# Pacing of the region-padding DMAs on the sync queue, and their order relative to the byte-row loads

A Trainium2 kernel in raw Bass, reviewed for correctness before it was run.

## The reference

~~~python
import numpy as np
import jax
import jax.numpy as jnp
def _softmax(x, axis=-1):
    return jax.nn.softmax(x, axis=axis)
def _gelu(x):
    return jax.nn.gelu(x, approximate=True)
def _silu(x):
    return jax.nn.silu(x)
def _sigmoid(x):
    return jax.nn.sigmoid(x)
def _layernorm(x, axis=-1, eps=1e-05):
    m = jnp.mean(x, axis=axis, keepdims=True)
    v = jnp.var(x, axis=axis, keepdims=True)
    return (x - m) / jnp.sqrt(v + eps)
def _scatter_add(tgt, idx, src, axis=0):
    return tgt.at[idx].add(src)
def _segment_sum(src, seg, n):
    return jax.ops.segment_sum(src, seg, n)
kernel_name = 'mk_lm_tower_d1_tok_ids512_r4_e95f8c'
def setup_inputs(seed: int=0):
    np.random.seed(seed)
    _w = jnp.asarray
    def _rec_inputs():
        import jax
        import jax.numpy as jnp
        _rk = jax.random.key(seed)
        x = jax.random.randint(jax.random.fold_in(_rk, 1), (32, 512), 0, 64, jnp.int32)
        return x
    x = _rec_inputs()
    def _L0_tok_setup():
        import jax, jax.numpy as jnp
        import numpy as np
        B, S, H = (8, 2048, 128)
        VOCAB = 25000
        NGRAM_NS = (3, 4, 5, 6, 7, 8)
        def _ngram_hash(bytes_seq, n, vocab):
            b, s = bytes_seq.shape
            L = s - n + 1
            ngrams = jnp.stack([bytes_seq[:, j:j + L] for j in range(n)], axis=-1)
            weights = jnp.power(jnp.float32(256.0), jnp.arange(n, dtype=jnp.float32))
            hash_values = jnp.sum(ngrams.astype(jnp.float32) * weights, axis=-1)
            return (hash_values % vocab).astype(jnp.int32)
        key = jax.random.key(seed)
        ks = jax.random.split(key, 6)
        bytes_input = jax.random.randint(ks[0], (B, S), 0, 64, dtype=jnp.int32)
        byte_emb = jax.random.normal(ks[1], (64, H), dtype=jnp.float32) * 0.02
        ngram_emb = jax.random.normal(ks[2], (6, VOCAB, H), dtype=jnp.float32) * 0.02
        ngram_gates = jnp.ones((6,), dtype=jnp.float32)
        lim = 1.0 / np.sqrt(2 * H)
        W_enc = jax.random.uniform(ks[3], (H, 2 * H), dtype=jnp.float32, minval=-lim, maxval=lim)
        b_enc = jax.random.uniform(ks[4], (H,), dtype=jnp.float32, minval=-lim, maxval=lim)
        return {'bytes_input': bytes_input, 'byte_emb': byte_emb, 'ngram_emb': ngram_emb, 'ngram_gates': ngram_gates, 'W_enc': W_enc, 'b_enc': b_enc}
    _L0_tok_all = _L0_tok_setup()
    _L0_tok_in = {k: v for k, v in _L0_tok_all.items() if k in ('byte_emb', 'ngram_emb', 'ngram_gates', 'W_enc', 'b_enc')}
    del _L0_tok_all
    def _L0_attn_setup():
        import jax, jax.numpy as jnp
        import numpy as np
        H, HEADS, LAYERS = (128, 4, 3)
        HD = H // HEADS
        FFN = 4 * H
        B, S = (4, 512)
        EPS = 1e-05
        SCALE_BASE = 512.0
        GAMMAS = (1.0 - np.exp(np.linspace(np.log(1.0 / 32.0), np.log(1.0 / 512.0), HEADS))).astype(np.float32)
        def _xpos(x, downscale):
            L, d = (x.shape[-2], x.shape[-1])
            half = d // 2
            s = (jnp.arange(half, dtype=jnp.float32) + 0.4 * d) / (1.4 * d)
            pos = jnp.arange(L, dtype=jnp.float32)
            scale = s[None, :] ** (pos[:, None] / SCALE_BASE)
            inv_freq = 1.0 / 10000.0 ** (jnp.arange(half, dtype=jnp.float32) / half)
            ang = pos[:, None] * inv_freq[None, :]
            if downscale:
                scale = 1.0 / scale
            sin_s = jnp.repeat(jnp.sin(ang) * scale, 2, axis=-1)
            cos_s = jnp.repeat(jnp.cos(ang) * scale, 2, axis=-1)
            x1, x2 = (x[..., 0::2], x[..., 1::2])
            rot = jnp.stack([-x2, x1], axis=-1).reshape(x.shape)
            return x * cos_s + rot * sin_s
        def _layernorm(x, w, b):
            m = x.mean(-1, keepdims=True)
            v = ((x - m) ** 2).mean(-1, keepdims=True)
            return (x - m) / jnp.sqrt(v + EPS) * w + b
        def _decay_mask(L):
            n = jnp.arange(L)
            nm = n[:, None] - n[None, :]
            g = jnp.asarray(GAMMAS)
            return jnp.where((nm >= 0)[None], g[:, None, None] ** jnp.maximum(nm, 0)[None], 0.0)
        def _msr(X, WQ, WK, WV, WG, WO, gnw, gnb, D):
            Q = _xpos(jnp.einsum('bsh,nhd->bnsd', X, WQ), False)
            K = _xpos(jnp.einsum('bsh,nhd->bnsd', X, WK), True)
            V = jnp.einsum('bsh,nhd->bnsd', X, WV)
            A = jnp.einsum('bnsd,bntd->bnst', Q, K) * D[None]
            Y = jnp.einsum('bnst,bntd->bnsd', A, V)
            Y = jnp.transpose(Y, (0, 2, 1, 3))
            m = Y.mean(-1, keepdims=True)
            v = ((Y - m) ** 2).mean(-1, keepdims=True)
            Yn = ((Y - m) / jnp.sqrt(v + EPS)).reshape(X.shape[0], X.shape[1], H) * gnw + gnb
            G = X @ WG
            return G * jax.nn.sigmoid(G) * Yn @ WO
        def _reference_tuple_inner(X, WQ, WK, WV, WG, WO, gn_w, gn_b, ln1_w, ln1_b, ln2_w, ln2_b, ffn_w1, ffn_b1, ffn_w2, ffn_b2):
            D = _decay_mask(X.shape[1])
            for l in range(LAYERS):
                Y = _msr(_layernorm(X, ln1_w[l], ln1_b[l]), WQ[l], WK[l], WV[l], WG[l], WO[l], gn_w[l], gn_b[l], D) + X
                Hn = _layernorm(Y, ln2_w[l], ln2_b[l])
                X = jax.nn.gelu(Hn @ ffn_w1[l] + ffn_b1[l], approximate=False) @ ffn_w2[l] + ffn_b2[l] + Y
            return (X, jnp.einsum('bsh,bth->bst', X, X))
        key = jax.random.key(seed)
        ks = jax.random.split(key, 10)
        rn = lambda k, shape, sc: jax.random.normal(k, shape, jnp.float32) * sc
        return {'X': rn(ks[0], (B, S, H), 1.0), 'WQ': rn(ks[1], (LAYERS, HEADS, H, HD), 1.0 / H), 'WK': rn(ks[2], (LAYERS, HEADS, H, HD), 1.0 / H), 'WV': rn(ks[3], (LAYERS, HEADS, H, HD), 1.0 / H), 'WG': rn(ks[4], (LAYERS, H, H), 1.0 / H), 'WO': rn(ks[5], (LAYERS, H, H), 1.0 / H), 'gn_w': jnp.ones((LAYERS, H), jnp.float32), 'gn_b': jnp.zeros((LAYERS, H), jnp.float32), 'ln1_w': jnp.ones((LAYERS, H), jnp.float32), 'ln1_b': jnp.zeros((LAYERS, H), jnp.float32), 'ln2_w': jnp.ones((LAYERS, H), jnp.float32), 'ln2_b': jnp.zeros((LAYERS, H), jnp.float32), 'ffn_w1': rn(ks[6], (LAYERS, H, FFN), (2.0 / (H + FFN)) ** 0.5), 'ffn_b1': jnp.zeros((LAYERS, FFN), jnp.float32), 'ffn_w2': rn(ks[7], (LAYERS, FFN, H), (2.0 / (H + FFN)) ** 0.5), 'ffn_b2': jnp.zeros((LAYERS, H), jnp.float32)}
    _L0_attn_all = _L0_attn_setup()
    _L0_attn_in = {k: v for k, v in _L0_attn_all.items() if k in ('WQ', 'WK', 'WV', 'WG', 'WO', 'gn_w', 'gn_b', 'ln1_w', 'ln1_b', 'ln2_w', 'ln2_b', 'ffn_w1', 'ffn_b1', 'ffn_w2', 'ffn_b2')}
    del _L0_attn_all
    def _L0_ffn_setup():
        import jax, jax.numpy as jnp
        import numpy as np
        B, N, D, E = (8, 2048, 128, 8)
        H = 2 * D
        key = jax.random.key(seed)
        ks = jax.random.split(key, 7)
        s = 0.02
        return {'x': jax.random.normal(ks[0], (B, N, D), dtype=jnp.float32), 'W1': jax.random.normal(ks[1], (E, D, H), dtype=jnp.float32) * s, 'b1': jnp.zeros((E, H), dtype=jnp.float32), 'W2': jax.random.normal(ks[2], (E, H, D), dtype=jnp.float32) * s, 'b2': jnp.zeros((E, D), dtype=jnp.float32), 'Wg': jax.random.normal(ks[3], (D, E), dtype=jnp.float32) * s, 'bg': jnp.zeros((E,), dtype=jnp.float32)}
    _L0_ffn_all = _L0_ffn_setup()
    _L0_ffn_in = {k: v for k, v in _L0_ffn_all.items() if k in ('W1', 'b1', 'W2', 'b2', 'Wg', 'bg')}
    del _L0_ffn_all
    return {'x': x, 'L0_tok_byte_emb': _L0_tok_in['byte_emb'], 'L0_tok_ngram_emb': _L0_tok_in['ngram_emb'], 'L0_tok_ngram_gates': _L0_tok_in['ngram_gates'], 'L0_tok_W_enc': _L0_tok_in['W_enc'], 'L0_tok_b_enc': _L0_tok_in['b_enc'], 'L0_attn_WQ': _L0_attn_in['WQ'], 'L0_attn_WK': _L0_attn_in['WK'], 'L0_attn_WV': _L0_attn_in['WV'], 'L0_attn_WG': _L0_attn_in['WG'], 'L0_attn_WO': _L0_attn_in['WO'], 'L0_attn_gn_w': _L0_attn_in['gn_w'], 'L0_attn_gn_b': _L0_attn_in['gn_b'], 'L0_attn_ln1_w': _L0_attn_in['ln1_w'], 'L0_attn_ln1_b': _L0_attn_in['ln1_b'], 'L0_attn_ln2_w': _L0_attn_in['ln2_w'], 'L0_attn_ln2_b': _L0_attn_in['ln2_b'], 'L0_attn_ffn_w1': _L0_attn_in['ffn_w1'], 'L0_attn_ffn_b1': _L0_attn_in['ffn_b1'], 'L0_attn_ffn_w2': _L0_attn_in['ffn_w2'], 'L0_attn_ffn_b2': _L0_attn_in['ffn_b2'], 'L0_ffn_W1': _L0_ffn_in['W1'], 'L0_ffn_b1': _L0_ffn_in['b1'], 'L0_ffn_W2': _L0_ffn_in['W2'], 'L0_ffn_b2': _L0_ffn_in['b2'], 'L0_ffn_Wg': _L0_ffn_in['Wg'], 'L0_ffn_bg': _L0_ffn_in['bg']}
def reference(x, L0_tok_byte_emb, L0_tok_ngram_emb, L0_tok_ngram_gates, L0_tok_W_enc, L0_tok_b_enc, L0_attn_WQ, L0_attn_WK, L0_attn_WV, L0_attn_WG, L0_attn_WO, L0_attn_gn_w, L0_attn_gn_b, L0_attn_ln1_w, L0_attn_ln1_b, L0_attn_ln2_w, L0_attn_ln2_b, L0_attn_ffn_w1, L0_attn_ffn_b1, L0_attn_ffn_w2, L0_attn_ffn_b2, L0_ffn_W1, L0_ffn_b1, L0_ffn_W2, L0_ffn_b2, L0_ffn_Wg, L0_ffn_bg):
    import jax
    import jax.numpy as jnp
    def _L0_tok_ref(bytes_input, byte_emb, ngram_emb, ngram_gates, W_enc, b_enc):
        import jax, jax.numpy as jnp
        import numpy as np
        B, S, H = (8, 2048, 128)
        VOCAB = 25000
        NGRAM_NS = (3, 4, 5, 6, 7, 8)
        def _ngram_hash(bytes_seq, n, vocab):
            b, s = bytes_seq.shape
            L = s - n + 1
            ngrams = jnp.stack([bytes_seq[:, j:j + L] for j in range(n)], axis=-1)
            weights = jnp.power(jnp.float32(256.0), jnp.arange(n, dtype=jnp.float32))
            hash_values = jnp.sum(ngrams.astype(jnp.float32) * weights, axis=-1)
            return (hash_values % vocab).astype(jnp.int32)
        b, s = bytes_input.shape
        byte_embeds = byte_emb[bytes_input]
        acc = jnp.zeros((b, s, H), dtype=byte_embeds.dtype)
        for i, n in enumerate(NGRAM_NS):
            idx = _ngram_hash(bytes_input, n, VOCAB)
            e = ngram_emb[i][idx]
            gate = jax.nn.sigmoid(ngram_gates[i])
            scaled = e / jnp.float32(n) * gate
            acc = acc.at[:, :s - n + 1].add(scaled)
        ngram_mean = acc / jnp.float32(len(NGRAM_NS))
        combined = jnp.concatenate([byte_embeds, ngram_mean], axis=-1)
        encoded = jnp.einsum('bsd,hd->bsh', combined, W_enc) + b_enc
        return encoded
    def _L0_attn_ref(X, WQ, WK, WV, WG, WO, gn_w, gn_b, ln1_w, ln1_b, ln2_w, ln2_b, ffn_w1, ffn_b1, ffn_w2, ffn_b2):
        import jax, jax.numpy as jnp
        import numpy as np
        H, HEADS, LAYERS = (128, 4, 3)
        HD = H // HEADS
        FFN = 4 * H
        B, S = (4, 512)
        EPS = 1e-05
        SCALE_BASE = 512.0
        GAMMAS = (1.0 - np.exp(np.linspace(np.log(1.0 / 32.0), np.log(1.0 / 512.0), HEADS))).astype(np.float32)
        def _xpos(x, downscale):
            L, d = (x.shape[-2], x.shape[-1])
            half = d // 2
            s = (jnp.arange(half, dtype=jnp.float32) + 0.4 * d) / (1.4 * d)
            pos = jnp.arange(L, dtype=jnp.float32)
            scale = s[None, :] ** (pos[:, None] / SCALE_BASE)
            inv_freq = 1.0 / 10000.0 ** (jnp.arange(half, dtype=jnp.float32) / half)
            ang = pos[:, None] * inv_freq[None, :]
            if downscale:
                scale = 1.0 / scale
            sin_s = jnp.repeat(jnp.sin(ang) * scale, 2, axis=-1)
            cos_s = jnp.repeat(jnp.cos(ang) * scale, 2, axis=-1)
            x1, x2 = (x[..., 0::2], x[..., 1::2])
            rot = jnp.stack([-x2, x1], axis=-1).reshape(x.shape)
            return x * cos_s + rot * sin_s
        def _layernorm(x, w, b):
            m = x.mean(-1, keepdims=True)
            v = ((x - m) ** 2).mean(-1, keepdims=True)
            return (x - m) / jnp.sqrt(v + EPS) * w + b
        def _decay_mask(L):
            n = jnp.arange(L)
            nm = n[:, None] - n[None, :]
            g = jnp.asarray(GAMMAS)
            return jnp.where((nm >= 0)[None], g[:, None, None] ** jnp.maximum(nm, 0)[None], 0.0)
        def _msr(X, WQ, WK, WV, WG, WO, gnw, gnb, D):
            Q = _xpos(jnp.einsum('bsh,nhd->bnsd', X, WQ), False)
            K = _xpos(jnp.einsum('bsh,nhd->bnsd', X, WK), True)
            V = jnp.einsum('bsh,nhd->bnsd', X, WV)
            A = jnp.einsum('bnsd,bntd->bnst', Q, K) * D[None]
            Y = jnp.einsum('bnst,bntd->bnsd', A, V)
            Y = jnp.transpose(Y, (0, 2, 1, 3))
            m = Y.mean(-1, keepdims=True)
            v = ((Y - m) ** 2).mean(-1, keepdims=True)
            Yn = ((Y - m) / jnp.sqrt(v + EPS)).reshape(X.shape[0], X.shape[1], H) * gnw + gnb
            G = X @ WG
            return G * jax.nn.sigmoid(G) * Yn @ WO
        def _reference_tuple_inner(X, WQ, WK, WV, WG, WO, gn_w, gn_b, ln1_w, ln1_b, ln2_w, ln2_b, ffn_w1, ffn_b1, ffn_w2, ffn_b2):
            D = _decay_mask(X.shape[1])
            for l in range(LAYERS):
                Y = _msr(_layernorm(X, ln1_w[l], ln1_b[l]), WQ[l], WK[l], WV[l], WG[l], WO[l], gn_w[l], gn_b[l], D) + X
                Hn = _layernorm(Y, ln2_w[l], ln2_b[l])
                X = jax.nn.gelu(Hn @ ffn_w1[l] + ffn_b1[l], approximate=False) @ ffn_w2[l] + ffn_b2[l] + Y
            return (X, jnp.einsum('bsh,bth->bst', X, X))
        return _reference_tuple_inner(X, WQ, WK, WV, WG, WO, gn_w, gn_b, ln1_w, ln1_b, ln2_w, ln2_b, ffn_w1, ffn_b1, ffn_w2, ffn_b2)[0]
    def _L0_ffn_ref(x, W1, b1, W2, b2, Wg, bg):
        import jax, jax.numpy as jnp
        import numpy as np
        B, N, D, E = (8, 2048, 128, 8)
        H = 2 * D
        Bs, Ns, Ds = x.shape
        xf = x.reshape(Bs * Ns, Ds)
        logits = xf @ Wg + bg
        idx = jnp.argmax(logits, axis=-1)
        out = jnp.zeros_like(xf)
        num_experts = W1.shape[0]
        for e in range(num_experts):
            h = jax.nn.relu(xf @ W1[e] + b1[e])
            y = h @ W2[e] + b2[e]
            out = jnp.where((idx == e)[:, None], y, out)
        return out.reshape(Bs, Ns, Ds)
    h = _L0_tok_ref(x, L0_tok_byte_emb, L0_tok_ngram_emb, L0_tok_ngram_gates, L0_tok_W_enc, L0_tok_b_enc)
    h = h + _L0_attn_ref(_layernorm(h, axis=-1), L0_attn_WQ, L0_attn_WK, L0_attn_WV, L0_attn_WG, L0_attn_WO, L0_attn_gn_w, L0_attn_gn_b, L0_attn_ln1_w, L0_attn_ln1_b, L0_attn_ln2_w, L0_attn_ln2_b, L0_attn_ffn_w1, L0_attn_ffn_b1, L0_attn_ffn_w2, L0_attn_ffn_b2)
    h = h + _L0_ffn_ref(_layernorm(h, axis=-1), L0_ffn_W1, L0_ffn_b1, L0_ffn_W2, L0_ffn_b2, L0_ffn_Wg, L0_ffn_bg)
    return h
_drawn_inputs = setup_inputs
def setup_inputs(seed=0):
    import zlib
    import numpy as np
    out = dict(_drawn_inputs(seed))
    spreads = {'L0_tok_ngram_gates': (1.0, 0.6),
     'L0_attn_gn_w': (1.0, 0.6),
     'L0_attn_gn_b': (0.0, 0.8),
     'L0_attn_ln1_w': (1.0, 0.6),
     'L0_attn_ln1_b': (0.0, 0.8),
     'L0_attn_ln2_w': (1.0, 0.2),
     'L0_attn_ln2_b': (0.0, 0.1),
     'L0_attn_ffn_b1': (0.0, 0.1),
     'L0_attn_ffn_b2': (0.0, 0.1),
     'L0_ffn_b1': (0.0, 0.493),
     'L0_ffn_b2': (0.0, 0.1),
     'L0_ffn_bg': (0.0, 0.1)}
    factors = {'L0_tok_ngram_emb': 3.587,
     'L0_attn_WQ': 6.827,
     'L0_attn_WK': 6.734,
     'L0_attn_WV': 6.729,
     'L0_attn_WG': 8.0,
     'L0_attn_WO': 7.866}
    for name, (base, spread) in spreads.items():
        noise = np.random.default_rng([zlib.crc32(name.encode()), seed]).standard_normal(out[name].shape)
        drawn = base * np.exp(spread * noise) if base else spread * noise
        out[name] = jnp.asarray(drawn.astype(out[name].dtype))
    for name, factor in factors.items():
        out[name] = (out[name] * factor).astype(out[name].dtype)
    return out
~~~

## The kernel before

This version passed the check below.

Parts that the change does not touch are left out, as marked.

~~~python
from contextlib import ExitStack
import numpy as np
import concourse.bass as bass
from concourse import mybir
F32 = mybir.dt.float32
BF16 = mybir.dt.bfloat16
I32 = mybir.dt.int32
U32 = mybir.dt.uint32
ALU = mybir.AluOpType
ACT = mybir.ActivationFunctionType
AX_X = mybir.AxisListType.X
P = 128
S = 512
CH = S // P
H = 128
HEADS = 4
HD = H // HEADS
LAYERS = 3
FFN = 512
FB = FFN // P
VOCAB = 64
GRAMS = (3, 4, 5, 6, 7, 8)
NG = len(GRAMS)
HASHES = 25000
E = 8
EH = 256
EB = EH // P
DONE = 1 << 20
LATER_GATHERS = (7.05, 12.5, 21.34, 22.17, 59.24, 65.47, 86.1, 94.55, 101.98, 104.91, 113.22, 119.36)
LAGS = ((0.13, 11.99), (28.45, 40.29))
EARLY = ((-15.83, 3.58), (12.53, 32.61))
CLOSING = ((2.51, 3.01), (1.38, 3.83))
AT = {
# ... lines 34 to 82 left out
    "dve x0": ((54.93,), (62.34,)),
    "dve row": ((3.11,), (3.47,)),
    "dve rn": ((18.94,), (10.8,)),
    "dve pick": ((45.96,), (49.17,)),
# ... lines 87 to 93 left out
TILE = 512
TC = TILE // P
SETS = 4
EPS = 1e-5
ROW = H + 4
NORMS = 2 * LAYERS
OWN = NORMS - 1
APART = 0.35
WIDE = H + 1
LT_COLS = 4 * H + WIDE + FFN + FB * WIDE
EXPERT_COLS = EH + EB * H + EB + H
# ... lines 105 to 110 left out
CONST, CONST_COLS = columns([
    ("cos", CH * 2 * H), ("sin", CH * 2 * H), ("causal", P), ("heads", P), ("eye", P),
    ("before", P), ("gram_scale", NG), ("beyond", 1), ("vocab", 1), ("byte", 1), ("token", CH), ("rank", E),
    ("region", E), ("half", 16), ("tile", 64), ("gram_row", NG),
    ("parity", 2)])
PARAM, PARAM_COLS = columns([
# ... lines 117 to 119 left out
LW, _ = columns([("qk", 2 * H), ("v", H), ("g", H), ("o", WIDE), ("w1", FFN), ("w2", FB * WIDE)])
EW, _ = columns([("w1", EH), ("w2", EB * H), ("b1", EB), ("b2", H)])
def constants(n_tokens):
# ... lines 123 to 132 left out
    sign = np.tile([-1.0, 1.0], half)
# ... lines 134 to 150 left out
    c[:, CONST["rank"]] = E - np.arange(E)
    c[:, CONST["region"]] = np.arange(E) * (n_tokens + TILE)
    c[:, CONST["half"]] = -0.5
    c[:, CONST["tile"]] = np.arange(64)
    c[:, CONST["parity"]] = (i[:, None] // HD) % 2 == np.arange(2)[None, :]
    return c
def tower_program(nc, x, gram_table, layer_w, params, consts, expert_w, out):
    n_tokens = out.shape[0]
    batches = n_tokens // S
    pairs = batches // 2
    rows = n_tokens // P
    region = n_tokens + TILE
    tiles = n_tokens // TILE + E - 1
    tiles += -tiles % SETS
    assert tiles + SETS <= 64
    slots = nc.dram_tensor("routed_rows", (E * region + TILE, ROW), F32, kind="Internal").ap()
    with ExitStack() as ctx:
        def sb(name, shape, dt=F32):
            return ctx.enter_context(nc.sbuf_tensor(name, shape, dt))
        def sem(name):
            return ctx.enter_context(nc.semaphore(name))
# ... lines 172 to 203 left out
        X = two(sb, "X", [P, CH, WIDE + 1])
# ... lines 205 to 216 left out
        qk = two(sb, "qk", [P, CH, 2 * H])
        V = two(sb, "V", [P, CH, H])
        tg = two(sb, "tg", [P, S])
        sw = two(sb, "sw", [P, S])
        qkT = two(sb, "qkT", [P, 2, 2, 2, P])
        kv = two(sb, "kv", [P, CH - 1, H])
        qm = two(sb, "qm", [P, 2, HEADS, 2 * P])
        sq = two(sb, "sq", [P, CH, H])
        ms = two(sb, "ms", [P, CH * HEADS])
        gr = two(sb, "gr", [P, CH * HEADS])
        zp = two(sb, "zp", [P, S])
        hid = two(sb, "hid", [P, 2, FB, 2 * P])
        A = [hid[s][:, :, :, :].rearrange("p h (c x) (y q) -> p h c (x y) q", c=2, q=P) for s in range(2)]
        qk2 = [hid[s][:, :, 0:2, :] for s in range(2)]
        squares = two(sb, "squares", [P, CH, WIDE])
        squares0 = two(sb, "squares0_", [P, CH, WIDE])
        ss = two(sb, "ss", [P, CH])
        rstd = two(sb, "rstd", [P, CH])
        ss0 = two(sb, "ss0", [P, CH])
        rstd0 = two(sb, "rstd0", [P, CH])
        row = two(sb, "row", [P, CH, ROW])
        logit = two(sb, "logit", [P, CH, E])
        top = two(sb, "top", [P, CH])
        picked = two(sb, "picked", [P, CH, E])
        pick_bf = two(sb, "pick_bf", [P, CH, E], BF16)
        place = two(sb, "place", [P, CH, E])
        slot_f = two(sb, "slot_f", [P, CH])
        slot = two(sb, "slot", [P, CH], U32)
        base = sb("base", [P, CH + 1, E])
        def lent(buf, at, shape, dt=F32):
            flat_buf = buf[:, :, :] if len(buf.shape) == 3 else buf[:, :, :, :].rearrange("p a c n -> p (a c) n")
            flat_buf = flat_buf.rearrange("p a n -> p (a n)")
            n = int(np.prod(shape))
            v = flat_buf[:, at:at + n]
            v = v if dt == F32 else v.bitcast(dt)
            return v if len(shape) == 1 else v.rearrange("p (a n) -> p a n", a=shape[0])
        GP = NG * P
        hv = lent(hid[0], 0, [NG, P])
        quot = lent(hid[0], GP, [NG, P])
        lane = lent(hid[0], 2 * GP, [4, P])
        limb = [lent(hid[1], n * GP, [NG, P]) for n in range(2)]
        xf = lent(hid[1], 2 * GP, [P + 8])
        mod_i = [lent(grams[1], n * GP, [NG, P], I32) for n in range(3)]
        quot_i = lent(grams[1], 3 * GP, [NG, P], I32)
        limb_i = lent(qk[0], 0, [NG, P], I32)
        sched = sb("sched", [1, 2, tiles - SETS], I32)
        cnt = sb("cnt", [1, 4, E])
        cnt_i = sb("cnt_i", [1, 2, E], I32)
        cum = sb("cum", [1, E])
        past = lent(squares[0], 0, [tiles - SETS, E])[0:1]
        pastn = lent(squares[1], 0, [tiles - SETS, E])[0:1]
        tiled = sb("tiled", [1, 3, tiles - SETS])
        pad = sb("pad", [P, TC, ROW])
        er = [lent(grams[0], j * TC * ROW, [TC, ROW]) for j in range(SETS)]
        ew = [lent(grams[1], j * EXPERT_COLS, [EXPERT_COLS]) for j in range(SETS)]
        e_id_in = sb("e_id_in", [P, SETS, TC], U32)
        e_id = sb("e_id", [P, SETS, TC], U32)
        exn, exT, ehb, ey = xn + V, xT + zp, sq + [h0[0][0], h0[1][0]], side_n + [h0[0][1], h0[1][1]]
        eh = [hid[j // 2][:, j % 2].rearrange("p (b x) n -> p b (x n)", b=EB) for j in range(SETS)]
        psum = ctx.enter_context(nc.psum_tensor("psum", [P, 8, 512], F32))
        def bank(s, k):
            return psum[:, 4 * s + k, :]
        def chunks(ap):
            return ap.rearrange("p (c n) -> p c n", c=CH)
        s_con, s_par, s_lw, s_x = sem("con_loaded"), sem("par_loaded"), sem("lw_loaded"), sem("x_loaded")
        s_v = sem("vector_steps_done")
        s_pool = sem("gpsimd_steps_done")
        s_p = sem("setup_gpsimd_steps")
        s_gate_t = sem("gate_tanh_ready")
        s_hash_i = sem("hash_sum_ready")
        s_hash_f = sem("setup_vector_steps")
        s_hash_T = sem("setup_tensor_steps")
        waits_passed = sem("waits_passed")
        g_done = halves("grams_gathered")
        x_in = two(sem, "bytes_loaded")
        hot = two(sem, "onehot_ready")
        acc_step = halves("gram_sum_steps")
        accT_p = two(sem, "gram_sum_transposed")
        accT_s = two(sem, "gram_sum_copied")
        h0_p = two(sem, "h0_in_psum")
        h0_s = two(sem, "h0_ready")
        n_ss = halves("norm_square_sums_ready")
        x_s = two(sem, "layer_output_ready")
        x0_s = two(sem, "layer_input_ready")
        x0_mom = two(sem, "embedding_moments_ready")
        x0_scale = two(sem, "embedding_rstd_ready")
        x0_ss = two(sem, "layer_input_square_sums_ready")
        x0_r = two(sem, "layer_input_rstd_ready")
        n_rstd = halves("norm_rstd_ready")
        n_out = halves("norm_applied")
        xT_p = halves("norm_transposed")
        xT_s = halves("norm_transpose_ready")
        proj_p = two(sem, "qk_then_v_and_g_in_psum")
        tg_s = two(sem, "v_and_gate_tanh_ready")
        sw_s = two(sem, "swish_ready")
        rope = two(sem, "rope_ready")
        qkT_p = two(sem, "qk_transposed")
        qkT_s = two(sem, "qk_transpose_ready")
        kv_p = two(sem, "states_in_psum")
        kv_m = two(sem, "states_masked")
        kv_s = two(sem, "states_ready")
        sc_p = two(sem, "scores_in_psum")
        sc_s = two(sem, "scores_masked")
        y_p = two(sem, "y_in_psum")
        y_sq = two(sem, "y_squared")
        ms_p = two(sem, "y_mean_squares_in_psum")
        y_ms = two(sem, "y_mean_squares_ready")
        y_r = two(sem, "y_rstd_ready")
        y_rb = two(sem, "y_rstd_spread")
        rT_y = two(sem, "y_rstd_transposed")
        z_s = two(sem, "z_ready")
        o_p = two(sem, "o_in_psum")
        y1_s = two(sem, "attention_residual_ready")
        f_p = two(sem, "ffn_hidden_in_psum")
        f_s = two(sem, "ffn_hidden_ready")
        ff_p = two(sem, "ffn_out_in_psum")
        r_mom = two(sem, "router_moments_ready")
        r_scale = two(sem, "router_rstd_ready")
        r_n = two(sem, "router_norm_applied")
        rT_p = two(sem, "router_norm_transposed")
        rT_s = two(sem, "router_transpose_ready")
        r_lg = two(sem, "logits_in_psum")
        r_pk = two(sem, "choice_ready")
        r_pos = two(sem, "places_in_psum")
        r_slot = two(sem, "slots_ready")
        r_done = two(sem, "rows_scattered")
        e_sched = sem("schedule_ready")
        e_pad = two(sem, "regions_padded")
        def each_set(name):
            return [sem(f"{name}{j}") for j in range(SETS)]
        e_in = each_set("tile_and_weights_loaded")
        e_xn = sem("tile_normed")
        e_T = sem("tile_transposed")
        e_xT = sem("tile_transpose_ready")
        e_hp = sem("expert_hidden_in_psum")
        e_hs = sem("expert_hidden_ready")
        e_yp = sem("expert_out_in_psum")
        e_hb = sem("tile_bias_added")
        e_ys = sem("expert_out_ready")
        e_out = each_set("expert_rows_stored")
        block = ctx.enter_context(nc.Block())
        def nth(it, per, k):
            return it * per + (k + 1)
        def wait_apart(eng, signal, value, carrier):
            eng.wait_ge(signal, value)
            eng.sem_inc(carrier, 1)
        ATTEND, FEED = 29.8, 14.4
        FIRST, EMBED, ROUTE = 20, 70.6, 62
        def one_by_one(lag, *parts):
            start = lag
            for part, length in parts:
                for point in part:
                    yield start + point
                start += length
        def by_progress(*streams):
            at = [next(stream) for stream in streams]
            while min(at) < DONE:
                n = at.index(min(at))
                at[n] = next(streams[n], DONE)
        def sequences(s, h, attend, feed):
            for it in range(pairs):
                for l in range(LAYERS):
                    yield attend(it, s, l, h), ATTEND
                    yield feed(it, s, l, h), FEED
        def early(part, after=0):
            for point in part:
                yield after + APART * point
        def beside(s, h, embed, route):
            yield early(embed(0, s, h)), FIRST + ROUTE + LAGS[s][h] - EARLY[s][h]
            for it in range(pairs):
                if it + 1 < pairs:
                    yield embed(it + 1, s, h), EMBED
                    yield route(it, s, h), ROUTE if it + 2 < pairs else ROUTE + EMBED
                else:
                    yield early(route(it, s, h), CLOSING[s][h]), 0
        def main_program(embed, attend, feed, route, *others):
            streams = [(s, h, LAGS[s][h]) for s in range(2) for h in range(2)]
            by_progress(*[one_by_one(lag + FIRST, *sequences(s, h, attend, feed)) for s, h, lag in streams],
                        *[one_by_one(EARLY[s][h], *beside(s, h, embed, route)) for s, h, _ in streams],
                        *[one_by_one(EARLY[s][h], *other(s, h)) for s, h, _ in streams for other in others])
        def at(name, h, l=0):
            return AT[name][h][l]
        def pads_done(group):
            groups = range(group % 2, group + 1, 2)
            blocks = sum(4 if g == 0 else 2 - (2 * g + 3 > n_tokens // TILE) for g in groups)
            return 16 * (E * blocks + (group % 2 == 0))
        def half_chunks(h):
            return range(2 * h, 2 * h + 2)
        CS = [slice(2 * h, 2 * h + 2) for h in range(2)]
        TS = [slice(2 * h * P, (2 * h + 2) * P) for h in range(2)]
        def wide(ap):
            return ap[:, 0:2 * WIDE].rearrange("p (c n) -> p c n", n=WIDE)
        def bank_a(s, h):
            return bank(s, 2 * h)
        def bank_b(s, h):
            return bank(s, 2 * h + 1)
        @block.sync
        def _(sp):
            def padded(row):
                return slots[row:row + TILE, :].rearrange("(p c) w -> p c w", p=P)
            def pad_block(block, group):
                for e in range(E):
                    sp.dma_start(padded(e * region + block * TILE), pad[:, :, :]).then_inc(e_pad[group % 2], 16)
            sp.wait_ge(s_p, 1)
            sp.dma_start(xi[0:rows, 0:P], x[0:batches, :].rearrange("b (q t) -> (b q) t", t=P)).then_inc(s_x, 16)
            sp.dma_start(xi[0:rows - 1, P:P + 7],
                         x[0:batches, :].rearrange("b (q t) -> (b q) t", t=P)[1:rows, 0:7]).then_inc(s_x, 16)
            sp.dma_start(con[:, :], consts).then_inc(s_con, 16)
            sp.dma_start(par[:, :], params).then_inc(s_par, 16)
            sp.dma_start(lw[:, :, :], layer_w.rearrange("l p n -> p l n")).then_inc(s_lw, 16)
            for s in range(2):
                sp.dma_start(xb[s][:, :], x[s:s + 1, :].partition_broadcast(P)).then_inc(x_in[s], 16)
            sp.wait_ge(s_hash_f, 5)
            for block in range(4):
                pad_block(block, 0)
            sp.dma_start(padded(E * region), pad[:, :, :]).then_inc(e_pad[0], 16)
            for it in range(1, pairs):
                if it > 1:
                    sp.wait_ge(e_pad[it % 2], pads_done(it - 2))
                for s in range(2):
                    if 2 * it + 2 + s <= n_tokens // TILE:
                        pad_block(2 * it + 2 + s, it)
                    sp.wait_ge(hot[s], nth(it - 1, 2, 1))
                    sp.dma_start(xb[s][:, :], x[it * 2 + s:it * 2 + s + 1, :].partition_broadcast(P))\
                      .then_inc(x_in[s], 16)
            for s in range(2):
                sp.wait_ge(x_in[s], 16 * pairs)
            def load_rows(off, j):
                sp.dma_start(er[j], slots[off, :].rearrange("(c p) w -> p c w", p=P)).then_inc(e_in[j], 16)
            def load_weights(ex, j):
                sp.dma_start(ew[j], expert_w[ex, :, :].rearrange("a p n -> (a p) n")).then_inc(e_in[j], 16)
            def first(j):
                return slice(j * region, j * region + TILE)
            for h in range(2):
                sp.wait_ge(acc_step[1][h], pairs * NG)
            for j in range(SETS):
                load_weights(slice(j, j + 1), j)
            for h in range(2):
                sp.wait_ge(acc_step[0][h], pairs * NG)
            for s in range(2):
                sp.wait_ge(r_done[s], 16 * CH * pairs)
            for group in (pairs - 2, pairs - 1):
                sp.wait_ge(e_pad[group % 2], pads_done(group))
            for j in range(SETS):
                load_rows(first(j), j)
            for j in range(SETS):
                sp.wait_ge(e_hb, j + 1)
                load_rows(first(SETS + j), j)
                sp.wait_ge(e_yp, j + 1)
                load_weights(slice(SETS + j, SETS + j + 1), j)
            sp.wait_ge(e_sched, 1)
            with sp.Fori(1, tiles // SETS) as it:
                for j in range(SETS):
                    tile = (it - 1) * SETS + j
                    sp.wait_ge(e_hb, nth(it, SETS, j))
                    off = sp.value_load(sched[0:1, 0, bass.ds(tile, 1)], min_val=0, max_val=E * region)
                    ex = sp.value_load(sched[0:1, 1, bass.ds(tile, 1)], min_val=0, max_val=E - 1)
                    load_rows(bass.ds(off, TILE), j)
                    sp.wait_ge(e_yp, nth(it, SETS, j))
                    load_weights(bass.ds(ex, 1), j)
            for j in range(SETS):
                sp.wait_ge(e_in[j], (tiles // SETS + 1) * 32)
        @block.gpsimd
        def _(pool):
            pool.memset(xi[:, :], 0).then_inc(s_p, 1)
            r24, r12 = pow(1 << 40, 1, HASHES), pow(1 << 20, 1, HASHES)
            for k, v in enumerate((r24, r12, -HASHES)):
                last = pool.memset(mult_i[:, k:k + 1], v)
            last.then_inc(s_p, 1)
            pool.wait_ge(s_p, 2)
            def times(k):
                return mult_i[:, k:k + 1].to_broadcast([P, NG * P])
            def flat(a):
                return a.rearrange("p g n -> p (g n)")
            pool.wait_ge(s_hash_f, 1)
            pool.tensor_tensor(flat(mod_i[0]), flat(mod_i[0]), times(0), ALU.mult)
            pool.tensor_tensor(flat(mod_i[1]), flat(mod_i[1]), times(1), ALU.mult).then_inc(s_p, 1)
            pool.wait_ge(s_p, 3)
            pool.tensor_tensor(flat(mod_i[0]), flat(mod_i[0]), flat(mod_i[1]), ALU.add).then_inc(s_p, 1)
            pool.wait_ge(s_p, 4)
            pool.tensor_tensor(flat(mod_i[0]), flat(mod_i[0]), flat(mod_i[2]), ALU.add).then_inc(s_hash_i, 1)
            pool.wait_ge(s_hash_f, 2)
            pool.tensor_tensor(flat(quot_i), flat(quot_i), times(2), ALU.mult).then_inc(s_p, 1)
            pool.wait_ge(s_p, 5)
            pool.tensor_tensor(flat(mod_i[0]), flat(mod_i[0]), flat(quot_i), ALU.add).then_inc(s_hash_i, 1)
            pool.wait_ge(s_hash_f, 4)
            step = [0]
            def link(ins):
                step[0] += 1
                ins.then_inc(s_pool, 1)
                pool.wait_ge(s_pool, step[0])
            def gathered(it, s, h):
                for n in range(2 * NG):
                    yield (1.25 * n - 15, 4.2 * n, LATER_GATHERS[n])[min(it, 2)]
                    if n == 0 and it:
                        pool.wait_ge(acc_step[s][h], it * NG)
                    g, c = n // 2, 2 * h + n % 2
                    at = (it * 2 + s) * CH + c
                    pool.indirect_dma_start(grams[s][:, g, c, :], None, gram_table,
                                            bass.IndirectOffsetOnAxis(ap=idx_all[:, g, at:at + 1], axis=0))\
                        .then_inc(g_done[s][h], 16)
            def gathers(s, h):
                for it in range(pairs):
                    yield gathered(it, s, h), (FIRST + LAGS[s][h] - EARLY[s][h], 72, 3 * (ATTEND + FEED))[min(it, 2)]
            def norm_rstd(it, s, k, h):
                pool.wait_ge(n_ss[s][h], nth(it, OWN, k))
                pool.tensor_tensor(rstd[s][:, CS[h]], ss[s][:, CS[h]], const("half")[:, 0:2], ALU.pow)\
                    .then_inc(n_rstd[s][h], 1)
            def rstd_in_place(ap):
                return pool.tensor_tensor(ap, ap, const("half")[:, 0:2].unsqueeze(2), ALU.pow)
            def embed(it, s, h):
                yield at("pool rstd0", h)
                pool.wait_ge(x0_mom[s], nth(it, 2, h))
                rstd_in_place(side_mom[s][:, CS[h], 1:2]).then_inc(x0_scale[s], 1)
                yield at("pool rstd", h)
                pool.wait_ge(x0_ss[s], nth(it, 2, h))
                pool.tensor_tensor(rstd0[s][:, CS[h]], ss0[s][:, CS[h]], const("half")[:, 0:2], ALU.pow)\
                    .then_inc(x0_r[s], 1)
            def attend(it, s, l, h):
                if l:
                    yield at("pool rstd1", h, l)
                    norm_rstd(it, s, 2 * l - 1, h)
                yield at("pool gr", h, l)
                n = CH * HEADS // 2
                c = slice(h * n, (h + 1) * n)
                pool.wait_ge(y_ms[s], nth(it * LAYERS + l, 2, h))
                pool.tensor_tensor(gr[s][:, c], ms[s][:, c], const("half")[:, 0:n], ALU.pow).then_inc(y_r[s], 1)
            def feed(it, s, l, h):
                yield at("pool rstd2", h, l)
                norm_rstd(it, s, 2 * l, h)
            def route(it, s, h):
                yield at("pool rstd_r", h)
                pool.wait_ge(r_mom[s], nth(it, 2, h))
                rstd_in_place(row[s][:, CS[h], H + 2:H + 3]).then_inc(r_scale[s], 1)
                yield at("pool scatter", h)
                pool.wait_ge(r_slot[s], nth(it, 2, h))
                pool.wait_ge(e_pad[max(it - 1, 0) % 2], pads_done(max(it - 1, 0)))
                for c in half_chunks(h):
                    pool.indirect_dma_start(slots, bass.IndirectOffsetOnAxis(ap=slot[s][:, c:c + 1], axis=0),
                                            row[s][:, c, :], None).then_inc(r_done[s], 16)
            main_program(embed, attend, feed, route, gathers)
            for s in range(2):
                for h in range(2):
                    pool.wait_ge(g_done[s][h], pairs * (16 * NG * 2))
            with pool.Fori(0, tiles // SETS) as it:
                for j in range(SETS):
                    wait_apart(pool, e_ys, nth(it, SETS, j + 2), waits_passed)
                    for c in range(TC):
                        pool.indirect_dma_start(out, bass.IndirectOffsetOnAxis(ap=e_id[:, j, c:c + 1], axis=0),
                                                ey[j][:, c, :], None, bounds_check=n_tokens - 1, oob_is_err=False)\
                            .then_inc(e_out[j], 16)
            for j in range(SETS):
                pool.wait_ge(e_out[j], (tiles // SETS) * (16 * TC))
        @block.scalar
        def _(act):
            act.wait_ge(s_par, 16)
            act.activation(gate[:, :], param("gates"), ACT.Tanh, scale=0.5).then_inc(s_gate_t, 1)
            def embed(it, s, h):
                yield at("act accT", h)
                act.wait_ge(accT_p[s], nth(it, 2, h))
                act.activation(side_T[s][:, TS[h]], bank_b(s, h)[:, 0:2 * P], ACT.Copy).then_inc(accT_s[s], 1)
                yield at("act h0", h)
                act.wait_ge(h0_p[s], nth(it, 2, h))
                act.activation(h0[s][it % 2][:, CS[h], :], chunks(bank_b(s, h))[:, 0:2, :], ACT.Copy).then_inc(h0_s[s], 1)
                yield at("act ss0", h)
                act.wait_ge(x0_s[s], nth(it, 2, h))
                square_sums(ss0, squares0, X0, s, h, x0_ss[s])
            def square_sums(dst, scratch, src, s, h, ready):
                for c in half_chunks(h):
                    last = act.activation(scratch[s][:, c, :], src[s][:, c, 1:], ACT.Square, scale=float(H) ** -0.5,
                                          accum_out=dst[s][:, c:c + 1])
                last.then_inc(ready, 1)
            def norm_apply(s, h, src, scale):
                for c in half_chunks(h):
                    last = act.activation(xn[s][:, c, :], src[s][:, c, 1:WIDE], ACT.Copy, scale=scale[s][:, c:c + 1])
                last.then_inc(n_out[s][h], 1)
            def norm_T(it, s, k, h, src, w, b):
                act.wait_ge(xT_p[s][h], nth(it, NORMS, k))
                act.activation(xT[s][:, TS[h]], src[:, 0:2 * P], ACT.Identity, bias=b, scale=w).then_inc(xT_s[s][h], 1)
            def attend(it, s, l, h):
                k = it * LAYERS + l
                yield at("act norm1_T", h, l)
                norm_T(it, s, 2 * l, h, bank_a(s, h), param("ln1_w", l), param("ln1_b", l))
                yield at("act v", h, l)
                act.wait_ge(proj_p[s], nth(k, 4, 2 * h + 1))
                act.activation(V[s][:, CS[h], :], chunks(bank_a(s, h))[:, 0:2, :], ACT.Copy)
                act.activation(tg[s][:, TS[h]], bank_a(s, h)[:, 2 * P:], ACT.Tanh, scale=0.5).then_inc(tg_s[s], 1)
                yield at("act qkT", h, l)
                act.wait_ge(qkT_p[s], nth(k, 2, h))
                act.activation(qkT[s][:, h].rearrange("p a c n -> p (a c n)"), bank_b(s, h), ACT.Copy)
                for j in range(2):
                    last = act.activation(qm[s][:, h, j, :], bank_b(s, h)[:, 0:2 * P], ACT.Copy,
                                          scale=const("parity")[:, j:j + 1])
                last.then_inc(qkT_s[s], 1)
                yield at("act sq", h, l)
                act.wait_ge(y_p[s], nth(k, 2, h))
                act.activation(sq[s][:, CS[h], :], chunks(bank_a(s, h))[:, 0:2, :], ACT.Square)
                act.activation(zp[s][:, TS[h]], bank_a(s, h)[:, 0:2 * P], ACT.Copy, scale=param("gn_w", l))\
                   .then_inc(y_sq[s], 1)
                yield at("act spread", h, l)
                n = CH * HEADS // 2
                act.wait_ge(y_r[s], nth(k, 2, h))
                act.activation(xn[s][:, CS[h], :].rearrange("p c (n d) -> p (c n) d", d=HD),
                               gr[s][:, h * n:(h + 1) * n].unsqueeze(2).to_broadcast([P, n, HD]), ACT.Copy)\
                   .then_inc(y_rb[s], 1)
                yield at("act ss1", h, l)
                act.wait_ge(y1_s[s], nth(k, 2, h))
                square_sums(ss, squares, Y1, s, h, n_ss[s][h])
            def feed(it, s, l, h):
                k = it * LAYERS + l
                yield at("act xn2", h, l)
                act.wait_ge(n_rstd[s][h], nth(it, OWN, 2 * l))
                norm_apply(s, h, Y1, rstd)
                yield at("act norm2_T", h, l)
                norm_T(it, s, 2 * l + 1, h, bank_a(s, h), param("ln2_w", l), param("ln2_b", l))
                for m in range(2):
                    yield at(f"act gelu{m}", h, l)
                    act.wait_ge(f_p[s], nth(k, 4, 2 * h + m))
                    src = (bank_a, bank_b)[m](s, h)
                    for f in range(2):
                        last = act.activation(hid[s][:, h, 2 * m + f, :], src[:, f * 2 * P:(f + 1) * 2 * P], ACT.Gelu,
                                              bias=param("ffn_b1", l * FB + 2 * m + f))
                    last.then_inc(f_s[s], 1)
                if l < LAYERS - 1:
                    yield at("act ss2", h, l)
                    act.wait_ge(x_s[s], nth(k, 2, h))
# ... lines 643 to 658 left out
            with act.Fori(0, tiles // SETS) as it:
# ... lines 660 to 666 left out
                copy_T(it + 1, 1)
        @block.vector
        def _(dve):
            step = [0]
# ... lines 671 to 748 left out
            dve.memset(ones_bf[:, :], 1.0)
            dve.memset(pad[:, :, :], 0.0)
            dve.tensor_copy(base[:, 0, :], const("region"))
            for s in range(2):
                dve.tensor_scalar(row[s][:, :, H:H + 1].bitcast(I32), const("token").unsqueeze(2), float((s - 2) * S), None,
                                  ALU.add)
                dve.memset(row[s][:, :, H + 3:H + 4], 0.0)
            dve.wait_ge(s_lw, 16)
            def centred(w):
# ... lines 758 to 779 left out
            for l in range(LAYERS):
# ... lines 781 to 785 left out
                link(dve.scalar_tensor_tensor(wv, vmean[:, :].unsqueeze(2).to_broadcast([P, HEADS, HD]),
                                              -1.0 / HD, wv, ALU.mult, ALU.add))
            link(dve.memset(pad[:, :, H:H + 1].bitcast(I32), n_tokens))
            link(dve.memset(pad[:, :, H + 2:H + 3], 1.0))
            dve.sem_inc(s_hash_f, 1)
            def norm_apply(s, h, src, scale):
# ... lines 792 to 889 left out
            def route(it, s, h):
                cs = CS[h]
                moments = row[s][:, :, H + 1:H + 3]
                yield at("dve row", h)
                if it:
                    dve.wait_ge(r_done[s], it * (16 * CH))
                dve.wait_ge(x_s[s], nth(it * LAYERS + LAYERS - 1, 2, h))
                token = row[s][:, cs, H:H + 1].bitcast(I32)
                dve.tensor_scalar(token, token, float(2 * S), None, ALU.add)
                for c in half_chunks(h):
                    last = dve.scalar_tensor_tensor(row[s][:, c, 0:H], X[s][:, c, 1:WIDE], X[s][:, c, 0:1],
                                                    h0[s][it % 2][:, c, :], ALU.add, ALU.add)
                link(last)
                side_norm(s, h, row[s][:, :, 0:H], moments, r_mom[s])
                yield at("dve rn", h)
                dve.wait_ge(r_scale[s], nth(it, 2, h))
                side_norm_apply(s, h, row[s][:, :, 0:H], moments, side_n[s]).then_inc(r_n[s], 1)
                def each(a):
                    return a.unsqueeze(2).to_broadcast([P, 2, E])
# ... lines 909 to 937 left out
            tile_no = con[0:1, CONST["tile"]][:, 0:later]
            link(dve.tensor_tensor(cnt[0:1, 0, :], base[0:1, 0, :], con[0:1, CONST["region"]], ALU.subtract))
            link(dve.tensor_scalar(cnt_i[0:1, 0, :], cnt[0:1, 0, :], -1.0, 0.0, ALU.add, ALU.max))
            link(dve.tensor_scalar(cnt_i[0:1, 0, :], cnt_i[0:1, 0, :], TILE.bit_length() - 1, None,
                                   ALU.logical_shift_right))
            link(dve.tensor_copy(cnt[0:1, 1, :], cnt_i[0:1, 0, :]))
# ... lines 944 to 952 left out
            link(dve.tensor_tensor(tiled[0:1, 2, :], tile_no, tiled[0:1, 1, :], ALU.subtract))
            link(dve.tensor_scalar(tiled[0:1, 2, :], tiled[0:1, 2, :], float(TILE), float(TILE), ALU.mult, ALU.add))
            link(dve.scalar_tensor_tensor(tiled[0:1, 2, :], tiled[0:1, 0, :], float(region), tiled[0:1, 2, :],
                                          ALU.mult, ALU.add))
            link(dve.tensor_scalar(sched[0:1, 0, :], tiled[0:1, 2, :], float(E * region), None, ALU.min))
            dve.tensor_scalar(sched[0:1, 1, :], tiled[0:1, 0, :], float(E - 1), None, ALU.min).then_inc(e_sched, 1)
            def normed(it, j, first=False):
# ... lines 960 to 987 left out
            with dve.Fori(1, tiles // SETS) as it:
                tiles_of(it)
        @block.tensor
        def _(pe):
            def mm(dst, lhsT, rhs, start=True, stop=True):
# ... lines 993 to 1177 left out
def packed(inputs):
# ... lines 1179 to 1200 left out
    x = a["x"]
    n_tokens = x.size
    table = a["L0_tok_ngram_emb"].reshape(-1, H)
    table = np.concatenate([table, np.zeros_like(table[:1])])
    return {"x": x, "gram_table": table, "layer_w": layer_w, "params": params,
            "consts": constants(n_tokens), "expert_w": expert_w}
def kernel(**inputs):
    import concourse.bacc as bacc
# ... lines 1209 to 1212 left out
    args = [nc.dram_tensor(k, v.shape, mybir.dt.from_np(v.dtype), kind="ExternalInput").ap()
            for k, v in arrays.items()]
    out = nc.dram_tensor("out", (batches * S, H), F32, kind="ExternalOutput").ap()
# ... lines 1216 to 1219 left out
~~~

## The change

The padding rows of the routed-row buffer used to go out in bursts: 33 DMAs at once for the first group, then up to 16 per later group. The change puts each padding DMA through a helper that counts what was issued per semaphore and waits before the next one, so that only two per semaphore are outstanding and the padding does not crowd the gathers and loads. It also issues each byte-row load before the padding of the same step, because that load is on the critical path. The totals on `e_pad` stay the same, so the waits on `pads_done` elsewhere are kept.

~~~diff
--- before.py
+++ after.py
@@ -413,11 +413,17 @@
         @block.sync
         def _(sp):
             def padded(row):
                 return slots[row:row + TILE, :].rearrange("(p c) w -> p c w", p=P)
+            issued = [0, 0]
+            def pad_rows(row, group):
+                if issued[group % 2] > 1:
+                    sp.wait_ge(e_pad[group % 2], 16 * (issued[group % 2] - 1))
+                sp.dma_start(padded(row), pad[:, :, :]).then_inc(e_pad[group % 2], 16)
+                issued[group % 2] += 1
             def pad_block(block, group):
                 for e in range(E):
-                    sp.dma_start(padded(e * region + block * TILE), pad[:, :, :]).then_inc(e_pad[group % 2], 16)
+                    pad_rows(e * region + block * TILE, group)
             sp.wait_ge(s_p, 1)
             sp.dma_start(xi[0:rows, 0:P], x[0:batches, :].rearrange("b (q t) -> (b q) t", t=P)).then_inc(s_x, 16)
             sp.dma_start(xi[0:rows - 1, P:P + 7],
                          x[0:batches, :].rearrange("b (q t) -> (b q) t", t=P)[1:rows, 0:7]).then_inc(s_x, 16)
@@ -428,18 +434,16 @@
                 sp.dma_start(xb[s][:, :], x[s:s + 1, :].partition_broadcast(P)).then_inc(x_in[s], 16)
             sp.wait_ge(s_hash_f, 5)
             for block in range(4):
                 pad_block(block, 0)
-            sp.dma_start(padded(E * region), pad[:, :, :]).then_inc(e_pad[0], 16)
+            pad_rows(E * region, 0)
             for it in range(1, pairs):
-                if it > 1:
-                    sp.wait_ge(e_pad[it % 2], pads_done(it - 2))
                 for s in range(2):
-                    if 2 * it + 2 + s <= n_tokens // TILE:
-                        pad_block(2 * it + 2 + s, it)
                     sp.wait_ge(hot[s], nth(it - 1, 2, 1))
                     sp.dma_start(xb[s][:, :], x[it * 2 + s:it * 2 + s + 1, :].partition_broadcast(P))\
                       .then_inc(x_in[s], 16)
+                    if 2 * it + 2 + s <= n_tokens // TILE:
+                        pad_block(2 * it + 2 + s, it)
             for s in range(2):
                 sp.wait_ge(x_in[s], 16 * pairs)
             def load_rows(off, j):
                 sp.dma_start(er[j], slots[off, :].rearrange("(c p) w -> p c w", p=P)).then_inc(e_in[j], 16)
~~~

## The check

The check is the build for the chip, then a run in the instruction-level simulator with its race detector on. The run must end, and the outputs must be finite and agree with the reference within bounds. The ways it can end:

A. it passes
B. a data race: two accesses to the same memory (SBUF, PSUM or DRAM) that nothing orders, a PSUM bank conflict among them
C. a semaphore race: a wait that different increments can meet, or an increment or clear that is not ordered with a wait and can change what the wait sees
D. deadlock or hang: instructions wait on each other for ever, whether the build finds the cycle, the simulator stops, or the run times out
E. NaN or inf turns up in an output or on the way
F. wrong values: finite, but they differ from the reference by more than the check allows
G. a read of memory that was never written or still holds another tile's data, or an access out of bounds
H. the build refuses the kernel: no space, an operand or instruction that the hardware rules do not allow, or a check of the builder such as low-precision accumulation
I. the chip stops the program with an error

## The review, before the run

Sizes: `x` is 32×512, so `n_tokens` = 16384, `pairs` = 16, `E` = 8 and `n_tokens // TILE` = 32.

**Totals on `e_pad`.** Group 0 issues 4·8 + 1 = 33 DMAs, which is 528. Groups 1 to 14 issue 16 each. Group 15 issues 8, because block 33 fails the `<= 32` test. Parity 0 ends at 16·145 and parity 1 at 16·120, and both match `pads_done(14)` and `pads_done(15)`. The count is safe.

**Hang.** `pad_rows` waits only for increments of DMAs it has already issued. Group `it` now follows `hot[s]` of step `it-1`, which is embedding work that does not need those pads. `route(it+1)` is the first wait for group `it`, and the embedding of `it-1` is long past by then. No cycle is visible.

**`xb[s]`.** It is still reloaded only after `sp.wait_ge(hot[s], nth(it - 1, 2, 1))`. Moving the pad after the load changes no ordering on `xb`. Safe.

**Pad source.** `pad` is filled before `s_hash_f` reaches 5, and `sp.wait_ge(s_hash_f, 5)` still precedes the first pad. Safe.

**Rows touched.** Through step `it` an expert holds at most 1024·(it+1) rows, which are blocks 0 to 2·it+1. Group `it` pads blocks 2·it+2 and 2·it+3. Pads and scatters are disjoint as long as `route(it)` really waits for group `it-1`.

**Meaning of the `e_pad` waits (least trusted).** Before the change every wait was exact. Group `it` was not issued until `sp.wait_ge(e_pad[it % 2], pads_done(it - 2))` had passed. When a value was awaited, only one set of increments could reach it, and any later increment came after that set. The two parity semaphores exist for this.

The new helper waits with `sp.wait_ge(e_pad[group % 2], 16 * (issued[group % 2] - 1))` while `issued` DMAs are already out. Trace the first group:
- DMA 0 and DMA 1 go out with no wait, each adding 16 to `e_pad[0]`.
- Before DMA 2 the wait is for 16. DMA 0 alone can meet it, DMA 1 alone can, or a mix of their partial engine increments.
- Before DMA 3 the wait is for 32, with DMAs 0, 1 and 2 possibly contributing. The same pattern holds for every later pad.

Sharing the sync queue does not settle which increments count. The Trainium skill's "DMA: Bandwidth & Descriptors" says that DMAs on one queue do not complete in order. It also says that two DMAs in flight on one semaphore can satisfy a threshold before the earlier one has fully landed, and it advises one semaphore per in-flight slot.

**Effect on the other waiters.** The group-boundary wait that kept `pads_done` exact is removed. The first pad of group 2 is issued after `e_pad[0]` >= 16·32, while one of the 33 group 0 pads may still be in flight. Pool's `pool.wait_ge(e_pad[max(it - 1, 0) % 2], pads_done(max(it - 1, 0)))` asks for 528. It can now be met by 32 pads of group 0 plus the first of group 2.

A late pad could then overwrite scattered rows. The last pad of group 0 is the spare tile at `E * region`, and the one before it belongs to expert 7. This is the data race that would follow, but the ambiguous wait sits earlier, at the third padding DMA.

If the simulator retires one queue's DMAs in order and the detector accepts that order, the run passes, since the counts and values are right. The code before takes care to keep these waits exact, which suggests that the detector judges them. How the unseen `g_done` waits are written is not known.

**Numerics, shapes, space.** The `padded(row)` view, dtype and destination rows are unchanged, and no new memory or semaphore is added.

Chances: A 15%, B 6%, C 73%, D 2%, E 0.5%, F 1.5%, G 1%, H 0.5%, I 0.5%.

Forecast: C

## The result

The version failed with a semaphore race.

~~~text
SemaphoreRace: SP (I-64) waits for semaphore $233 regions_padded0 >= 16, which can be met by SP (I-61) (incremented it to 16) and also by SP (I-62) (incremented it to 32): on hardware the wait may pass after either.
~~~

## The repair

A later version passed the same check. Against the failing version:

~~~diff
--- before.py
+++ after.py
@@ -410,20 +410,20 @@
             return bank(s, 2 * h)
         def bank_b(s, h):
             return bank(s, 2 * h + 1)
         @block.sync
         def _(sp):
             def padded(row):
                 return slots[row:row + TILE, :].rearrange("(p c) w -> p c w", p=P)
             issued = [0, 0]
             def pad_rows(row, group):
-                if issued[group % 2] > 1:
-                    sp.wait_ge(e_pad[group % 2], 16 * (issued[group % 2] - 1))
+                if issued[group % 2] and issued[group % 2] % 2 == 0:
+                    sp.wait_ge(e_pad[group % 2], 16 * issued[group % 2])
                 sp.dma_start(padded(row), pad[:, :, :]).then_inc(e_pad[group % 2], 16)
                 issued[group % 2] += 1
             def pad_block(block, group):
                 for e in range(E):
                     pad_rows(e * region + block * TILE, group)
             sp.wait_ge(s_p, 1)
             sp.dma_start(xi[0:rows, 0:P], x[0:batches, :].rearrange("b (q t) -> (b q) t", t=P)).then_inc(s_x, 16)
             sp.dma_start(xi[0:rows - 1, P:P + 7],
                          x[0:batches, :].rearrange("b (q t) -> (b q) t", t=P)[1:rows, 0:7]).then_inc(s_x, 16)
~~~

## Why

**The fault.** Two lines of `pad_rows` cause it: `if issued[group % 2] > 1:` and `sp.wait_ge(e_pad[group % 2], 16 * (issued[group % 2] - 1))`. The helper waits for all but one of the DMAs already issued on a semaphore. When it waits, one more DMA than the value counts is already out, and nothing says which of them must supply the increments.

**How the message comes about.** `issued` starts at `[0, 0]`.
- The first two padding DMAs of group 0 go out with no wait, each adding 16 to `e_pad[0]`.
- Before the third, `issued[0]` is 2, so the wait is for 16·(2 − 1) = 16.

That is the only wait for 16 on this semaphore, so the reported SP (I-64) is the wait before the third pad. I-61 and I-62 are the two pads before it, which bring the count to 16 and 32. Either can meet the wait, so passing it does not tell which pad has landed. Each later wait has the same form; the tool reports the first.

**Why it is more than a pacing matter.** The pads write disjoint rows from a source that no longer changes, so a loose throttle corrupts nothing by itself. The semaphore, however, is also read by Pool through `pads_done`. The old `sp.wait_ge(e_pad[it % 2], pads_done(it - 2))` kept groups of one parity apart, and the change removed it. Group 2's first pad is then allowed at 16·32 = 512, while all of group 0 is 528. By the count alone, increments from group 2 could help Pool's wait for 528 to pass with group 0 data still outstanding.

**The repair.** It changes two lines: the condition becomes `if issued[group % 2] and issued[group % 2] % 2 == 0:` and the value `16 * issued[group % 2]`. Before the third pad the wait is now for 32, which needs every increment of both pads. The wait drains the semaphore, two more go out, and the next wait asks for 64. No other increments can substitute, so this cures the helper's ambiguous waits and is not only a way past the check. At most two pads per semaphore are outstanding, as the change intended.

The repair keeps the new order of the `xb` load and the padding, and does not restore the `pads_done(it - 2)` wait. That order is unrelated to the fault. For odd groups the helper restores the old separation: group 1 has 16 pads, so group 3's first pad waits for 16·16 = 256, which is `pads_done(1)`.

**What is not settled.** Group 0 has 33 pads, an odd number. In the repaired version group 2's first pad therefore goes out with no wait on `e_pad[0]`, whose last exact wait was for 512. By semaphore 0 alone, Pool's wait for 528 could be met by either of two pads, yet the check passed.

One ordering is available. Group 1's pads follow on the same queue, and SP waits exactly for the first 14 of them before group 2's first pad. The Trainium skill's "DMA: Bandwidth & Descriptors" says an engine's semaphore write lands after all its earlier writes. If all pads use the same 16 engines, group 0's last pad has landed by then. Whether the checker uses this, or has another reason, is not shown. Putting the `pads_done(it - 2)` wait back before each group's pads would make the boundary exact without that argument (not run).

## On a chip

No harm on a chip is shown, and none comes from the reported wait itself. By the semaphore's count alone, a Pool wait on `pads_done` could pass while pad data is still in flight, and a late pad could then overwrite scattered rows. This rests on the code and on the skill's statement that DMAs sharing a semaphore can fill the count before the earlier one has landed; no chip run is shown, and the long gap between padding and scatter in the schedule may make it rare. The order of an engine's semaphore writes, named above, may even prevent it: between two groups of one parity an `xb` load is issued after the earlier group's pads on the same queue, and `hot` is awaited before the later group's. The code that makes `hot` wait for that load is left out here, so this is not settled.

## The review in hindsight

The review was right. The deciding step was to put numbers into the helper: "Before DMA 2 the wait is for 16. DMA 0 alone can meet it, DMA 1 alone can, or a mix of their partial engine increments." That is the pair and the value in the tool's message. It also compared this with the exact waits of the version before, and placed the possible data race behind the semaphore race in order.

One estimate is too small, going by the count alone. The review says "one of the 33 group 0 pads may still be in flight" at 512 of 528. Since the count sums single engine increments, 15 engines could have posted all 33 and one engine only 17 (15·33 + 17 = 512). That leaves one engine's share of up to 16 pads outstanding. The letter does not depend on it.

## What to carry to other kernels

When a change adds a sliding window to DMAs that share one semaphore, compare each wait value with 16 times the DMAs issued on it by then. A wait for fewer than all of them can be met by different increments, unless some order makes sure that the counted ones had landed before the uncounted DMAs were issued, and queue order did not excuse it here. When the sender waits before sending more, let it wait for everything issued so far, as the repair's helper does, or give each in-flight slot its own semaphore, as the skill advises. Then check again every other engine that waits on the same semaphore, group boundaries with odd counts included.
